# A change to a kernel

A Trainium2 kernel in Tile for eight cores. Each change is traced through the code before it is run; then its result is given, and at the end why.

## The reference

~~~python
import numpy as np
import jax
import jax.numpy as jnp
def _softmax(x, axis=-1):
    return jax.nn.softmax(x, axis=axis)
def _gelu(x):
    return jax.nn.gelu(x, approximate=True)
def _silu(x):
    return jax.nn.silu(x)
def _sigmoid(x):
    return jax.nn.sigmoid(x)
def _layernorm(x, axis=-1, eps=1e-05):
    m = jnp.mean(x, axis=axis, keepdims=True)
    v = jnp.var(x, axis=axis, keepdims=True)
    return (x - m) / jnp.sqrt(v + eps)
def _scatter_add(tgt, idx, src, axis=0):
    return tgt.at[idx].add(src)
def _segment_sum(src, seg, n):
    return jax.ops.segment_sum(src, seg, n)
kernel_name = 'mk_seq_postln_d1_jaxref_r8_422bff'
def setup_float32(seed: int=0):
    np.random.seed(seed)
    _w = jnp.asarray
    def _L0_attn_setup():
        import jax, jax.numpy as jnp
        import numpy as np
        B, T, C, R = (8, 128, 128, 64)
        EPS = 1e-05
        key = jax.random.key(0)
        ks = jax.random.split(key, 8)
        x = jax.random.normal(ks[0], (B, T, C), dtype=jnp.float32)
        W_attn = jax.random.normal(ks[1], (3 * C, C), dtype=jnp.float32) * 0.02
        W_proj = jax.random.normal(ks[2], (C, C), dtype=jnp.float32) * 0.02
        lora_attn_A = jax.random.normal(ks[3], (C, R), dtype=jnp.float32) * 0.02
        lora_attn_B = jax.random.normal(ks[4], (R, 3 * C), dtype=jnp.float32) * 0.02
        lora_proj_A = jax.random.normal(ks[5], (C, R), dtype=jnp.float32) * 0.02
        lora_proj_B = jax.random.normal(ks[6], (R, C), dtype=jnp.float32) * 0.02
        bn_gamma = jnp.ones((3 * C,), dtype=jnp.float32)
        bn_beta = jnp.zeros((3 * C,), dtype=jnp.float32)
        return {'x': x, 'W_attn': W_attn, 'W_proj': W_proj, 'lora_attn_A': lora_attn_A, 'lora_attn_B': lora_attn_B, 'lora_proj_A': lora_proj_A, 'lora_proj_B': lora_proj_B, 'bn_gamma': bn_gamma, 'bn_beta': bn_beta}
    _L0_attn_in = _L0_attn_setup()
    def _L0_ffn_setup():
        import jax, jax.numpy as jnp
        import numpy as np
        B, L, D = (4, 256, 128)
        E, K, S = (8, 2, 2)
        F = 176
        SCALE = 1.0
        INIT = 0.02
        def _swiglu(x, wg, wu, wd):
            return jax.nn.silu(x @ wg) * (x @ wu) @ wd
        key = jax.random.key(0)
        ks = jax.random.split(key, 8)
        return {'hidden_states': jax.random.normal(ks[0], (B, L, D), jnp.float32), 'gate_w': jax.random.normal(ks[1], (D, E), jnp.float32) * INIT, 'exp_gate': jax.random.normal(ks[2], (E, D, F), jnp.float32) * INIT, 'exp_up': jax.random.normal(ks[3], (E, D, F), jnp.float32) * INIT, 'exp_down': jax.random.normal(ks[4], (E, F, D), jnp.float32) * INIT, 'sh_gate': jax.random.normal(ks[5], (S, D, F), jnp.float32) * INIT, 'sh_up': jax.random.normal(ks[6], (S, D, F), jnp.float32) * INIT, 'sh_down': jax.random.normal(ks[7], (S, F, D), jnp.float32) * INIT}
    _L0_ffn_in = _L0_ffn_setup()
    _d = {'L0_attn_x': _L0_attn_in['x'], 'L0_attn_W_attn': _L0_attn_in['W_attn'], 'L0_attn_W_proj': _L0_attn_in['W_proj'], 'L0_attn_lora_attn_A': _L0_attn_in['lora_attn_A'], 'L0_attn_lora_attn_B': _L0_attn_in['lora_attn_B'], 'L0_attn_lora_proj_A': _L0_attn_in['lora_proj_A'], 'L0_attn_lora_proj_B': _L0_attn_in['lora_proj_B'], 'L0_attn_bn_gamma': _L0_attn_in['bn_gamma'], 'L0_attn_bn_beta': _L0_attn_in['bn_beta'], 'L0_ffn_gate_w': _L0_ffn_in['gate_w'], 'L0_ffn_exp_gate': _L0_ffn_in['exp_gate'], 'L0_ffn_exp_up': _L0_ffn_in['exp_up'], 'L0_ffn_exp_down': _L0_ffn_in['exp_down'], 'L0_ffn_sh_gate': _L0_ffn_in['sh_gate'], 'L0_ffn_sh_up': _L0_ffn_in['sh_up'], 'L0_ffn_sh_down': _L0_ffn_in['sh_down']}
    _x0 = _d['L0_attn_x']
    _d['L0_attn_x'] = jax.random.normal(jax.random.fold_in(jax.random.key(0), 1), (4, 512, 128), dtype=_x0.dtype)
    del _x0
    return _d
def reference_float32(L0_attn_x, L0_attn_W_attn, L0_attn_W_proj, L0_attn_lora_attn_A, L0_attn_lora_attn_B, L0_attn_lora_proj_A, L0_attn_lora_proj_B, L0_attn_bn_gamma, L0_attn_bn_beta, L0_ffn_gate_w, L0_ffn_exp_gate, L0_ffn_exp_up, L0_ffn_exp_down, L0_ffn_sh_gate, L0_ffn_sh_up, L0_ffn_sh_down):
    def _L0_attn_ref(x, W_attn, W_proj, lora_attn_A, lora_attn_B, lora_proj_A, lora_proj_B, bn_gamma, bn_beta):
        import jax, jax.numpy as jnp
        import numpy as np
        B, T, C, R = (8, 128, 128, 64)
        EPS = 1e-05
        Bb, Tt, Cc = x.shape
        Wm_attn = W_attn + (lora_attn_A @ lora_attn_B).reshape(W_attn.shape)
        xa = jnp.einsum('btc,dc->btd', x, Wm_attn)
        mean = xa.mean(axis=(0, 1))
        var = xa.var(axis=(0, 1))
        xa = (xa - mean) * jax.lax.rsqrt(var + EPS) * bn_gamma + bn_beta
        q, k, v = jnp.split(xa, 3, axis=-1)
        scale = 1.0 / jnp.sqrt(jnp.asarray(Cc, dtype=x.dtype))
        att = jnp.einsum('btc,bsc->bts', q, k) * scale
        causal = jnp.tril(jnp.ones((Tt, Tt), dtype=bool))
        att = jnp.where(causal[None, :, :], att, -jnp.inf)
        att = jax.nn.softmax(att, axis=-1)
        y = jnp.einsum('bts,bsc->btc', att, v)
        y = jnp.einsum('btc,dc->btd', y, W_proj)
        Wm_proj = W_proj + (lora_proj_A @ lora_proj_B).reshape(W_proj.shape)
        y = jnp.einsum('btc,dc->btd', y, Wm_proj)
        return y
    def _L0_ffn_ref(hidden_states, gate_w, exp_gate, exp_up, exp_down, sh_gate, sh_up, sh_down):
        import jax, jax.numpy as jnp
        import numpy as np
        B, L, D = (4, 256, 128)
        E, K, S = (8, 2, 2)
        F = 176
        SCALE = 1.0
        INIT = 0.02
        def _swiglu(x, wg, wu, wd):
            return jax.nn.silu(x @ wg) * (x @ wu) @ wd
        Bx, Lx, Dx = hidden_states.shape
        x = hidden_states.reshape(-1, Dx)
        T = x.shape[0]
        shared = jnp.zeros_like(x)
        for i in range(sh_gate.shape[0]):
            shared = shared + _swiglu(x, sh_gate[i], sh_up[i], sh_down[i])
        logits = x @ gate_w
        probs = jax.nn.softmax(logits.astype(jnp.float32), axis=-1)
        w, sel = jax.lax.top_k(probs, K)
        w = w / jnp.sum(w, axis=-1, keepdims=True)
        w = w.astype(hidden_states.dtype)
        Wte = jnp.zeros((T, exp_gate.shape[0]), hidden_states.dtype)
        Wte = Wte.at[jnp.arange(T)[:, None], sel].add(w)
        routed = jnp.zeros_like(x)
        for e in range(exp_gate.shape[0]):
            routed = routed + Wte[:, e:e + 1] * _swiglu(x, exp_gate[e], exp_up[e], exp_down[e])
        out = shared + SCALE * routed
        return out.reshape(Bx, Lx, Dx)
    x = L0_attn_x
    x = _layernorm(x + _L0_attn_ref(x, L0_attn_W_attn, L0_attn_W_proj, L0_attn_lora_attn_A, L0_attn_lora_attn_B, L0_attn_lora_proj_A, L0_attn_lora_proj_B, L0_attn_bn_gamma, L0_attn_bn_beta), axis=-1)
    x = _layernorm(x + _L0_ffn_ref(x, L0_ffn_gate_w, L0_ffn_exp_gate, L0_ffn_exp_up, L0_ffn_exp_down, L0_ffn_sh_gate, L0_ffn_sh_up, L0_ffn_sh_down), axis=-1)
    return x
_drawn_inputs = setup_float32
def setup_float32(seed=0):
    import zlib
    import numpy as np
    out = dict(_drawn_inputs(seed))
    spreads = {'L0_attn_bn_gamma': (1.0, 0.6), 'L0_attn_bn_beta': (0.0, 0.8)}
    factors = {'L0_attn_W_attn': 5.357,
     'L0_attn_W_proj': 4.666,
     'L0_attn_lora_attn_A': 8.0,
     'L0_attn_lora_attn_B': 8.0,
     'L0_attn_lora_proj_A': 8.0,
     'L0_attn_lora_proj_B': 8.0,
     'L0_ffn_gate_w': 8.0,
     'L0_ffn_exp_gate': 8.0,
     'L0_ffn_exp_up': 8.0,
     'L0_ffn_exp_down': 8.0,
     'L0_ffn_sh_gate': 5.932,
     'L0_ffn_sh_up': 5.907,
     'L0_ffn_sh_down': 5.878}
    for name, (base, spread) in spreads.items():
        noise = np.random.default_rng([zlib.crc32(name.encode()), seed]).standard_normal(out[name].shape)
        drawn = base * np.exp(spread * noise) if base else spread * noise
        out[name] = jnp.asarray(drawn.astype(out[name].dtype))
    for name, factor in factors.items():
        out[name] = (out[name] * factor).astype(out[name].dtype)
    return out
def setup_inputs():
    return {k: jnp.asarray(v).astype(jnp.bfloat16) for k, v in setup_float32(0).items()}
def reference(**inputs):
    out = reference_float32(**{k: v.astype(jnp.float32) for k, v in inputs.items()})
    return jax.tree.map(lambda v: v.astype(jnp.bfloat16), out)
~~~

## The kernel

This version passes the check below.

~~~python
from contextlib import ExitStack
import ml_dtypes
import numpy as np
import concourse.bass as bass
from concourse import mybir
from concourse.libnrt import (
    PhysicalAddress,
    get_dma_mask_from_physical,
    logical_to_physical_core_id,
)
F32 = mybir.dt.float32
F32R = mybir.dt.float32r
BF16 = mybir.dt.bfloat16
ALU = mybir.AluOpType
ACTF = mybir.ActivationFunctionType
AX = mybir.AxisListType
POOL = mybir.EngineType.Pool
NEG = -1.0e30
EPS = 1e-5
def input_shard_spec():
    return {}
def kernel(tc, ins, outs):
    nc = tc.nc
    P = 128
    N_TOK = 2048
    E = P + 8
    x = ins["L0_attn_x"]
    out = outs[0]
    sc = 1.0 / float(np.sqrt(128.0))
    tri = np.arange(P)
    strict = np.where(tri[None, :] < tri[:, None], 0.0, NEG)
    incl = np.where(tri[None, :] <= tri[:, None], 0.0, NEG)
    mask_tab = nc.inline_tensor(np.stack([strict, incl]).astype(ml_dtypes.bfloat16), name="mask_tab")
    with ExitStack() as ctx:
        cp = ctx.enter_context(tc.tile_pool(name="const", bufs=1))
        wk = ctx.enter_context(tc.tile_pool(name="work", bufs=2))
        ps = ctx.enter_context(tc.tile_pool(name="ps", bufs=8, space=bass.MemoryType.PSUM))
        ctx.enter_context(tc.manual_schedule())
        def psum(shape, dtype=F32):
            return ps.tile(shape, dtype, tag="ps", name="ps")
        def sb(shape, dtype, name):
            return cp.tile(shape, dtype, name=name)
        mm = nc.tensor.matmul
        xs = sb([P, 8, 258], BF16, "xs")
        nc.vector.memset(xs[:, :, 0:1], 1.0)
        nc.vector.memset(xs[:, :, 257:258], 1.0)
        dummy = sb([P, 2], F32, "dummy")
        nc.vector.memset(dummy[:], 0.0)
        nc.scalar.preload_act_table_set("natural_log_exp_and_others")
        warm = sb([P, 512], BF16, "warm")
        nc.vector.memset(warm[:], 0.0)
        A1 = sb([P, 64], BF16, "A1")
        B1 = sb([64, 384], BF16, "B1")
        W3 = sb([P, 3, P], BF16, "W3")
        xv = x[:, :, :].flatten().rearrange("(p n c) -> p n c", p=P, n=8)
        nc.gpsimd.dma_start(out=B1[:], in_=ins["L0_attn_lora_attn_B"][:, :])
        nc.sync.dma_start(out=A1[:], in_=ins["L0_attn_lora_attn_A"][:, :])
        nc.sync.dma_start(out=W3[:], in_=ins["L0_attn_W_attn"][:, :].rearrange("(i t) c -> i t c", t=3))
        for m in range(0, 8, 2):
            nc.sync.dma_start(out=xs[:, m:m + 2, 1:257], in_=xv[:, m:m + 2, :])
        pid_a = nc.scalar.partition_id()
        bq = pid_a // 2
        hq = pid_a % 2
        xk = sb([P, 2, 2, P], BF16, "xk")
        xb = x[:, :, :].rearrange("b (h p j) c -> b h p j c", h=2, j=2)
        own = xb[bass.ds(bq, 1), :, :, bass.ds(hq, 1), :].rearrange("b h p j c -> p (b h j) c")
        oth = xb[bass.ds(bq, 1), :, :, bass.ds(1 - hq, 1), :].rearrange("b h p j c -> p (b h j) c")
        hold = sb([P, 1], BF16, "hold")
        nc.scalar.copy(hold[:], A1[:, 0:1])
        nc.scalar.dma_start(out=xk[:, :, 0, :], in_=own)
        nc.scalar.dma_start(out=xk[:, :, 1, :], in_=oth)
        mask = sb([P, 4, P], BF16, "mask")
        nc.scalar.dma_start(
            out=mask[:, 3, :], in_=mask_tab[bass.ds(hq, 1), :, :].rearrange("o p s -> p (o s)")
        )
        ident = sb([P, P], BF16, "ident")
        nc.gpsimd.memset(ident[:], 1.0)
        nc.gpsimd.affine_select(
            out=ident[:], in_=ident[:], compare_op=ALU.is_equal, fill=0.0, base=0, pattern=[[-1, P]],
            channel_multiplier=1,
        )
        A2 = sb([P, 64], BF16, "A2")
        B2 = sb([64, P], BF16, "B2")
        Wp = sb([P, P], BF16, "Wp")
        gbr = sb([6, P], BF16, "gbr")
        gw = sb([P, 8], BF16, "gw")
        nc.sync.dma_start(out=gbr[0:3, :], in_=ins["L0_attn_bn_gamma"][:].rearrange("(b j) -> b j", j=P))
        nc.sync.dma_start(out=gbr[3:6, :], in_=ins["L0_attn_bn_beta"][:].rearrange("(b j) -> b j", j=P))
        nc.gpsimd.dma_start(out=gw[:], in_=ins["L0_ffn_gate_w"][:, :])
        nc.gpsimd.dma_start(out=A2[:], in_=ins["L0_attn_lora_proj_A"][:, :])
        nc.gpsimd.dma_start(out=B2[:], in_=ins["L0_attn_lora_proj_B"][:, :])
        nc.gpsimd.dma_start(out=Wp[:], in_=ins["L0_attn_W_proj"][:, :])
        wg = sb([P, 1408 + 384], BF16, "wg")
        wu = sb([P, 1408 + 384], BF16, "wu")
        wd = sb([P, 14, P], BF16, "wd")
        pid_s = nc.sync.partition_id()
        mhalf = sb([P, 2], F32, "mhalf")
        nc.vector.memset(mhalf[:], -0.5)
        epst = sb([P, 1], F32, "epst")
        nc.vector.memset(epst[:], EPS)
        identf = sb([P, P], F32, "identf")
        nc.vector.memset(mask[:, 0:3, :], 0.0)
        nc.vector.memset(wg[:, 1760:1792], 0.0)
        nc.vector.memset(wu[:, 1760:1792], 0.0)
        nc.vector.memset(wd[96:128, 13, :], 0.0)
        nc.vector.tensor_copy(identf[:], ident[:])
        identr = sb([P, P], F32R, "identr")
        nc.vector.tensor_copy(identr[:], ident[:])
        cent = sb([P, E], BF16, "cent")
        nc.vector.tensor_scalar(cent[:, 0:P], ident[:], -1.0 / P, None, ALU.add)
        nc.gpsimd.affine_select(
            out=mask[:, 2, :], in_=mask[:, 2, :], compare_op=ALU.is_ge, fill=NEG, base=0, pattern=[[-1, P]],
            channel_multiplier=1,
        )
        warm_ps = psum([P, 512])
        def keep_warm(n, cols=512):
            for _ in range(n):
                mm(warm_ps[:, 0:cols], lhsT=warm[:, 0:P], rhs=warm[:, 0:cols], start=True, stop=True)
        keep_warm(3)
        keep_warm(1, 256)
        near = [sb([P, 3, 2, P], BF16, f"near{h}") for h in range(2)]
        far = [sb([P, 2, P], BF16, f"far{h}") for h in range(2)]
        cc = ctx.enter_context(
            tc.collective(
                replica_groups=[list(range(8))], shared_outs=[t[:] for t in near + far], sems=4
            )
        )
        m2_ps = psum([P, 130])
        mm(m2_ps[:], lhsT=warm[:, 0:P], rhs=warm[:, 0:130], start=True, stop=False)
        at_ps = psum([64, P], BF16)
        nc.tensor.transpose(at_ps[:], A1[:], ident[:])
        AT = sb([64, P], BF16, "AT")
        nc.vector.tensor_copy(AT[:], at_ps[:])
        wt_ps = psum([P, 384])
        wt3 = wt_ps[:].rearrange("c (i t) -> c t i", t=3)
        for s in range(3):
            mm(wt3[:, s, :], lhsT=W3[:, s, :], rhs=ident[:], start=(s == 0), stop=False)
        for s in range(3):
            mm(wt3[:, s, :], lhsT=B1[:, s * P:(s + 1) * P], rhs=AT[:], start=False, stop=(s == 2))
        WT = sb([P, 384], F32, "WT")
        nc.vector.tensor_copy(WT[:], wt_ps[:])
        WTh = sb([P, 256], BF16, "WTh")
        nc.scalar.copy(WTh[:], WT[:, 0:256])
        WTl = sb([P, 256], BF16, "WTl")
        nc.vector.tensor_sub(WTl[:], WT[:, 0:256], WTh[:])
        gb_ps = psum([P, 6], BF16)
        gb = sb([P, 2, 3], F32, "gb")
        cst = sb([P, 2], F32, "cst")
        gks = sb([P, 1], F32, "gks")
        for m in range(8):
            mm(m2_ps[:, 0:129], lhsT=xs[:, m, 1:129], rhs=xs[:, m, 0:129], start=False, stop=False)
            mm(m2_ps[:, 1:130], lhsT=xs[:, m, 129:257], rhs=xs[:, m, 129:258], start=False, stop=(m == 7))
        m2 = sb([P, 130], F32, "m2")
        nc.vector.tensor_scalar(m2[:], m2_ps[:], 1.0 / N_TOK, None, ALU.mult)
        wm_ps = psum([P, 3, P])
        for b in range(3):
            nc.tensor.transpose(wm_ps[:, b, :], WT[:, b * P:(b + 1) * P], identf[:])
        cg_ps = psum([P, 8])
        mm(cg_ps[:], lhsT=cent[:, 0:P], rhs=gw[:], start=True, stop=True)
        Wqk = sb([P, 2, P], F32, "Wqk")
        nc.scalar.copy(Wqk[:], wm_ps[:, 0:2, :])
        Wv = sb([P, P], F32, "Wv")
        Wm = [Wqk[:, 0, :], Wqk[:, 1, :], Wv[:]]
        xt_ps = psum([P, 4, P], BF16)
        for h in range(2):
            for o in range(2):
                nc.tensor.transpose(xt_ps[:, 2 * h + o, :], xk[:, h, o, :], ident[:])
        cg = sb([P, 8], F32, "cg")
        A2f = sb([P, 64], F32, "A2f")
        nc.gpsimd.tensor_copy(A2f[:], A2[:])
        nc.vector.tensor_copy(cg[:], cg_ps[:])
        st_ps = [psum([P, 130]) for _ in range(3)]
        for b in range(2):
            mm(st_ps[b][:], lhsT=WT[:, b * P:(b + 1) * P], rhs=m2[:], start=True, stop=True)
        a2_ps = psum([64, E])
        mm(a2_ps[:, 0:P], lhsT=A2[:], rhs=cent[:, 0:P], start=True, stop=True)
        mm(a2_ps[:, P:E], lhsT=A2f[:], rhs=cg[:], start=True, stop=True)
        nc.tensor.transpose(gb_ps[:], gbr[:], ident[0:6, 0:6])
        mm(st_ps[2][:], lhsT=WT[:, 2 * P:3 * P], rhs=m2[:], start=True, stop=True)
        xkT = sb([P, 2, 2, P], BF16, "xkT")
        nc.scalar.copy(xkT[:].rearrange("c h o p -> c (h o) p"), xt_ps[:])
        nc.scalar.copy(Wv[:], wm_ps[:, 2, :])
        A2T = sb([64, E], F32, "A2T")
        B2f = sb([64, P], F32, "B2f")
        pace = sb([P, 1], BF16, "pace")
        nc.scalar.copy(A2T[:], a2_ps[:])
        nc.gpsimd.tensor_copy(pace[:], xk[:, 1, 1, 0:1])
        Wpf = sb([P, P], F32, "Wpf")
        nc.gpsimd.tensor_copy(Wpf[:], Wp[:])
        nc.gpsimd.tensor_copy(B2f[:], B2[:])
        nc.gpsimd.tensor_copy(wg[:, 1408:1409], pace[:])
        cgh = cent[:, P:E]
        cgl = sb([P, 8], BF16, "cgl")
        nc.gpsimd.tensor_copy(cgh, cg[:])
        nc.gpsimd.tensor_sub(cgl[:], cg[:], cgh)
        for w, shn in ((wg, "L0_ffn_sh_gate"), (wu, "L0_ffn_sh_up")):
            nc.sync.dma_start(
                out=w[:, 1408:1760].rearrange("c (s f) -> c s f", s=2),
                in_=ins[shn][:, :, :].rearrange("s c f -> c s f"),
            )
        for w, exn in ((wg, "L0_ffn_exp_gate"), (wu, "L0_ffn_exp_up")):
            nc.sync.dma_start(
                out=w[:, 0:1408].rearrange("c (e f) -> c e f", e=8),
                in_=ins[exn][:, :, :].rearrange("e c f -> c e f"),
            )
        shd = ins["L0_ffn_sh_down"][:, :, :].rearrange("s f d -> (s f) d")
        nc.sync.dma_start(out=wd[:, 11:13, :], in_=shd[0:256, :].rearrange("(k p) d -> p k d", p=P))
        nc.sync.dma_start(out=wd[0:96, 13, :], in_=shd[256:352, :])
        nc.sync.dma_start(
            out=wd[:, 0:11, :],
            in_=ins["L0_ffn_exp_down"][:, :, :].flatten().rearrange("(p k d) -> p k d", p=P, k=11),
        )
        q_ps = psum([P, 2, P])
        mm(q_ps[:], lhsT=WTh[:, 0:P], rhs=xkT[:, :, 0, :], start=True, stop=False)
        mm(q_ps[:], lhsT=WTl[:, 0:P], rhs=xkT[:, :, 0, :], start=False, stop=True)
        k_ps = [psum([P, 2, P]) for _ in range(2)]
        def keys(h):
            mm(k_ps[h][:], lhsT=WTh[:, P:2 * P], rhs=xkT[:, h, :, :], start=True, stop=False)
            mm(k_ps[h][:], lhsT=WTl[:, P:2 * P], rhs=xkT[:, h, :, :], start=False, stop=True)
        wpt_ps = psum([P, E])
        mm(wpt_ps[:, 0:P], lhsT=Wp[:], rhs=cent[:, 0:P], start=True, stop=False)
        mm(wpt_ps[:, P:E], lhsT=Wpf[:], rhs=cg[:], start=False, stop=False)
        mm(wpt_ps[:], lhsT=B2f[:], rhs=A2T[:], start=False, stop=True)
        keys(0)
        keys(1)
        nmean = sb([P, 3], F32, "nmean")
        msq = sb([P, 3], F32, "msq")
        ex2 = sb([P, 3], F32, "ex2")
        var = sb([P, 3], F32, "var")
        rst = sb([P, 3], F32, "rst")
        junk = [sb([P, P], F32, f"junk{b}") for b in range(3)]
        def second(b):
            nc.vector.tensor_tensor_reduce(
                out=junk[b][:], in0=st_ps[b][:, 1:129], in1=Wm[b], scale=1.0, scalar=EPS, op0=ALU.mult,
                op1=ALU.add, accum_out=ex2[:, b:b + 1],
            )
        def first(b):
            nc.vector.tensor_reduce(
                out=nmean[:, b:b + 1], in_=st_ps[b][:, 0:130:129], axis=AX.X, op=ALU.add, negate=True
            )
        def variance(b):
            nc.vector.tensor_scalar(
                var[:, b:b + 1], ex2[:, b:b + 1], msq[:, b:b + 1], EPS, ALU.subtract, ALU.max
            )
        second(0)
        first(0)
        first(1)
        second(1)
        nc.vector.tensor_mul(msq[:, 0:2], nmean[:, 0:2], nmean[:, 0:2])
        nc.vector.tensor_copy(gb[:].rearrange("p a b -> p (a b)"), gb_ps[:])
        variance(0)
        variance(1)
        nc.vector.tensor_scalar(gks[:], gb[:, 0, 1:2], sc, None, ALU.mult)
        first(2)
        second(2)
        nc.vector.tensor_mul(msq[:, 2:3], nmean[:, 2:3], nmean[:, 2:3])
        nc.vector.tensor_mul(cst[:, 0:1], gks[:], gb[:, 0, 0:1])
        nc.vector.tensor_mul(cst[:, 1:2], gks[:], gb[:, 1, 0:1])
        variance(2)
        qc = sb([P, 2, P], F32, "qc")
        lnv = sb([P, 2], F32, "lnv")
        nc.scalar.activation(lnv[:], var[:, 0:2], ACTF.Ln)
        nc.scalar.activation(qc[:, 0, :], q_ps[:, 0, :], ACTF.Identity, bias=nmean[:, 0:1], scale=1.0)
        nc.scalar.activation(rst[:, 0:2], lnv[:], ACTF.Exp, scale=-0.5)
        c10 = sb([P, 2], F32, "c10")
        nc.gpsimd.tensor_tensor(rst[:, 2:3], var[:, 2:3], mhalf[:, 0:1], ALU.pow)
        WpT = sb([P, E], F32, "WpT")
        nc.scalar.copy(WpT[:], wpt_ps[:])
        kT = sb([P, 2, 2 * P], F32, "kT")
        nc.scalar.copy(kT[:, 0, :], k_ps[0][:].rearrange("c o p -> c (o p)"))
        nc.scalar.activation(qc[:, 1, :], q_ps[:, 1, :], ACTF.Identity, bias=nmean[:, 0:1], scale=1.0)
        nc.scalar.copy(kT[:, 1, :], k_ps[1][:].rearrange("c o p -> c (o p)"))
        s0_ps = psum([P, 2, P])
        s1_ps = psum([P, 4, P])
        mm(s0_ps[:], lhsT=ident[:], rhs=mask[:, 2:4, :], start=True, stop=False)
        nc.vector.scalar_tensor_tensor(
            out=c10[:, 0:1], in0=rst[:, 0:1], scalar=rst[:, 1:2], in1=cst[:, 0:1], op0=ALU.mult, op1=ALU.mult
        )
        nc.vector.tensor_mul(c10[:, 1:2], rst[:, 1:2], cst[:, 1:2])
        qs = [sb([P, P], F32, "qs0"), sb([P, P], F32, "qs1")]
        nc.vector.tensor_scalar(qs[0][:], qc[:, 0, :], c10[:, 0:1], c10[:, 1:2], ALU.mult, ALU.add)
        nc.scalar.activation(qs[1][:], qc[:, 1, :], ACTF.Identity, bias=c10[:, 1:2], scale=c10[:, 0:1])
        MT = sb([P, E], F32, "MT")
        mt_ps = psum([P, E])
        mm(mt_ps[:], lhsT=Wpf[:], rhs=WpT[:], start=True, stop=True)
        mm(s1_ps[:], lhsT=ident[:], rhs=mask[:], start=True, stop=False)
        av = sb([P, 2], F32, "av")
        aMT = sb([P, E], F32, "aMT")
        bbc = sb([P, P], F32, "bbc")
        nc.vector.scalar_tensor_tensor(
            out=aMT[:], in0=mt_ps[:], scalar=rst[:, 2:3], in1=gb[:, 0, 2:3].to_broadcast([P, E]), op0=ALU.mult,
            op1=ALU.mult,
        )
        nc.vector.tensor_mul(av[:, 0:1], rst[:, 2:3], gb[:, 0, 2:3])
        nc.scalar.copy(MT[:], mt_ps[:])
        nc.vector.scalar_tensor_tensor(
            out=av[:, 1:2], in0=nmean[:, 2:3], scalar=av[:, 0:1], in1=gb[:, 1, 2:3], op0=ALU.mult, op1=ALU.add
        )
        mm(s0_ps[:], lhsT=qs[0][:], rhs=kT[:, 0, :], start=False, stop=True)
        g_ps = psum([P, E])
        mm(g_ps[:], lhsT=Wv[:], rhs=aMT[:], start=True, stop=True)
        mm(s1_ps[:], lhsT=qs[1][:], rhs=kT[:], start=False, stop=True)
        Gh = sb([P, E], BF16, "Gh")
        Gl = sb([P, E], BF16, "Gl")
        xG = sb([P, 4, E], F32, "xG")
        xres = sb([P, 2, E], F32, "xres")
        nmax = [sb([P, 1], F32, f"nmax{h}") for h in range(2)]
        p_sb = [sb([P, 2 * h + 2, P], F32R, f"p{h}") for h in range(2)]
        lsum = [sb([P, 1], F32, f"lsum{h}") for h in range(2)]
        rl = [sb([P, 1], F32, f"rl{h}") for h in range(2)]
        pT = [sb([P, 2, P], F32, "pT0"), sb([P, 4, P], F32, "pT1")]
        z1 = [sb([P, E], F32, "z10"), sb([P, E], F32, "z11")]
        def flat(t):
            return t[:].rearrange("t a s -> t (a s)")
        def peak(h, s_ps):
            nc.vector.reduce_max(nmax[h][:], flat(s_ps), axis=AX.X, negate=True)
        def soften(h, s_ps):
            nc.scalar.activation(
                p_sb[h][:], s_ps[:], ACTF.Exp, bias=nmax[h][:], scale=1.0, accum_out=lsum[h][:]
            )
        def flip(h, i, copy):
            for a in range(2):
                nc.tensor.transpose(pt_ps[h + i][:, a, :], p_sb[h][:, 2 * i + a, :], identr[:])
            copy(pT[h][:, 2 * i:2 * i + 2, :], pt_ps[h + i][:])
        def mix(h, o_ps, blocks):
            for a in blocks:
                mm(o_ps[:], lhsT=pT[h][:, a, :], rhs=xG[:, a, :], start=(a == 0), stop=(a == 2 * h + 1))
        def residual(h, o_ps):
            nc.vector.scalar_tensor_tensor(
                out=z1[h][:], in0=o_ps[:], scalar=rl[h][:], in1=xres[:, h, :], op0=ALU.mult, op1=ALU.add
            )
        peak(0, s0_ps)
        nc.vector.tensor_copy(bbc[:], av[:, 1:2].to_broadcast([P, P]))
        nc.scalar.copy(Gh[:], g_ps[:])
        soften(0, s0_ps)
        nc.vector.tensor_sub(Gl[:], g_ps[:], Gh[:])
        peak(1, s1_ps)
        pt_ps = [psum([P, 2, P], F32R) for _ in range(3)]
        flip(0, 0, nc.scalar.copy)
        xg_ps = [psum([P, 2, E]) for _ in range(2)]
        for i in range(2):
            for o in range(2):
                for part, g in enumerate((Gh, Gl)):
                    mm(xg_ps[i][:, o, :], lhsT=xkT[:, i, o, :], rhs=g[:], start=(part == 0), stop=(part == 1))
        nc.scalar.copy(xG[:, 0:2, :], xg_ps[0][:])
        nc.vector.tensor_copy(xG[:, 2:4, :], xg_ps[1][:])
        r_ps = [psum([P, E]), None]
        def centred(h):
            mm(r_ps[h][:], lhsT=xkT[:, h, 0, :], rhs=cent[:], start=True, stop=False)
            mm(r_ps[h][:, P:E], lhsT=xkT[:, h, 0, :], rhs=cgl[:], start=False, stop=False)
            mm(r_ps[h][:], lhsT=bbc[:], rhs=MT[:], start=False, stop=True)
        centred(0)
        soften(1, s1_ps)
        o0_ps = psum([P, E])
        mix(0, o0_ps, range(2))
        nc.vector.reciprocal(rl[0][:], lsum[0][:])
        nc.vector.tensor_copy(xres[:, 0, :], r_ps[0][:])
        residual(0, o0_ps)
        flip(1, 0, nc.scalar.copy)
        x1 = [sb([P, P], F32, f"x1{h}") for h in range(2)]
        x1T = [sb([P, P], BF16, f"x1T{h}") for h in range(2)]
        nm = [sb([P, 1], F32, f"nm{h}") for h in range(2)]
        sq = [sb([P, P], F32, f"sq{h}") for h in range(2)]
        ve = [sb([P, 1], F32, f"ve{h}") for h in range(2)]
        rs = [sb([P, 1], F32, f"rs{h}") for h in range(2)]
        m8 = [sb([P, 8], F32, f"m8{h}") for h in range(2)]
        nmr = [sb([P, 1], F32, f"nmr{h}") for h in range(2)]
        th = [sb([P, 8], F32, f"th{h}") for h in range(2)]
        sel = [sb([P, 8], F32, f"sel{h}") for h in range(2)]
        wx = [sb([P, 8, 16], BF16, f"wx{h}") for h in range(2)]
        def power(h):
            nc.vector.tensor_tensor_reduce(
                out=sq[h][:], in0=z1[h][:, 0:P], in1=z1[h][:, 0:P], scale=1.0 / P, scalar=EPS, op0=ALU.mult,
                op1=ALU.add, accum_out=ve[h][:],
            )
        def rsqrt(h):
            nc.gpsimd.tensor_tensor(rs[h][:], ve[h][:], mhalf[:, 0:1], ALU.pow)
        def turn(src):
            t_ps = psum([P, P])
            nc.tensor.transpose(t_ps[:], src[:], identf[:])
            return t_ps
        def normal(h):
            nc.vector.tensor_scalar(x1[h][:], z1[h][:, 0:P], rs[h][:], None, ALU.mult)
        groups = [(11, 3), (0, 4), (4, 3), (7, 3), (10, 1)]
        def project(w, h, gi):
            c0, n = groups[gi]
            dst = psum([P, n, P])
            for k in range(n):
                ch = c0 + k
                if ch < 11:
                    lhsT = w[:, 0:1408].rearrange("c (p k) -> c k p", k=11)[:, ch, :]
                else:
                    lhsT = w[:, 1408 + (ch - 11) * P:1408 + (ch - 10) * P]
                mm(dst[:, k, :], lhsT=lhsT, rhs=x1T[h][:], start=True, stop=True)
            return dst
        def act(h, gi, g_ps):
            n = groups[gi][1]
            sg = wk.tile([P, 4, P], BF16, name="sg", bufs=8)
            nc.scalar.activation(sg[:, 0:n, :], g_ps[:], ACTF.Silu)
            return sg
        def weigh(eng, h, gi, sg, wb):
            c0, n = groups[gi]
            if c0 == 11:
                return sg
            sw = wk.tile([P, 4, P], BF16, name="sw", bufs=8)
            eng.tensor_mul(sw[:, 0:n, :], sg[:, 0:n, :], wb[:].unsqueeze(1).to_broadcast([P, n, P]))
            return sw
        def lift(h, gi, u_ps):
            c0, n = groups[gi]
            us = wk.tile([P, 4, P], BF16, name="us", bufs=8)
            nc.scalar.copy(us[:, 0:n, :], u_ps[:])
            return us
        def gated(h, gi, sw, u):
            n = groups[gi][1]
            hh = wk.tile([P, 4, P], BF16, name="hh", bufs=8)
            nc.vector.tensor_mul(hh[:, 0:n, :], sw[:, 0:n, :], u[:, 0:n, :])
            return hh
        def down(h, gi, hh, y_ps, last):
            c0, n = groups[gi]
            for k in range(n):
                mm(
                    y_ps, lhsT=hh[:, k, :], rhs=wd[:, c0 + k, :], start=False,
                    stop=(last and k == n - 1),
                )
        def send():
            for arm in tc.SwitchCoreId([POOL], n=128):
                r = arm.logical % 8
                base = arm.logical - r
                dst_phys = logical_to_physical_core_id(base, arm.node_id_4)
                if r:
                    pa = PhysicalAddress.from_phys(dst_phys, node_id=arm.node_id_4)
                    for h in range(2):
                        slot = far[h][:, r - 6, :] if r >= 6 else near[h][:, r // 2, r % 2, :]
                        cc.remote_dma(
                            slot, near[h][:, 0, 0, :], remote_sem=cc.sems[2 * h + (r >= 6)],
                            pid=pa.pnc, routing_id=pa.rid,
                            dma_engine_mask=get_dma_mask_from_physical(arm.pa.phys, dst_phys),
                        )
                else:
                    cc.wait_entry_barrier(synchronizes=[])
                    def lanes(ranks):
                        return sum(
                            get_dma_mask_from_physical(
                                logical_to_physical_core_id(base + rr, arm.node_id_4), dst_phys
                            ).bit_count()
                            for rr in ranks
                        )
                    for h in range(2):
                        cc.wait_inc(cc.sems[2 * h], lanes(range(1, 6)), acquire=[near[h][:]])
                        cc.wait_inc(cc.sems[2 * h + 1], lanes(range(6, 8)), acquire=[far[h][:]])
        y2_ps = [psum([P, 256]), psum([P, 256])]
        lgs = [z1[h][:, P:E] for h in range(2)]
        wbs = [y2_ps[h][:, 128:256] for h in range(2)]
        def top2(h):
            nc.vector.max(m8[h][:], lgs[h])
        def midpoint(h):
            nc.gpsimd.tensor_scalar(nm[h][:], m8[h][:, 0:1], m8[h][:, 1:2], -0.5, ALU.add, ALU.mult)
        def shifted(h):
            nc.gpsimd.tensor_mul(nmr[h][:], nm[h][:], rs[h][:])
        def squash(h):
            nc.scalar.activation(th[h][:], lgs[h], ACTF.Tanh, bias=nmr[h][:], scale=rs[h][:])
        def chosen(h):
            nc.vector.tensor_scalar(sel[h][:], lgs[h], m8[h][:, 1:2], 0.5, ALU.is_ge, ALU.mult)
        def weights(h):
            nc.vector.scalar_tensor_tensor(
                out=wx[h][:], in0=th[h][:].unsqueeze(2).to_broadcast([P, 8, 16]), scalar=1.0,
                in1=sel[h][:].unsqueeze(2).to_broadcast([P, 8, 16]), op0=ALU.add, op1=ALU.mult,
            )
        def spread(h):
            mm(wbs[h], lhsT=wx[h][:].rearrange("t e r -> t (e r)"), rhs=ident[:], start=True, stop=True)
        wb = [sb([P, P], BF16, f"wb{h}") for h in range(2)]
        gt, up, sg, us, sw, hh, flipped = {}, {}, {}, {}, {}, {}, {}
        def gate(*i):
            gt[i] = project(wg, *i)
        def rise(*i):
            up[i] = project(wu, *i)
        def silu(*i):
            sg[i] = act(*i, gt[i])
        def carry(*i):
            us[i] = lift(*i, up[i])
        def spin(*i, eng=nc.vector):
            sw[i] = weigh(eng, *i, sg[i], wb[i[0]])
        def join(*i):
            hh[i] = gated(*i, sw.get(i, sg[i]), us.get(i, up[i]))
        def fall(*i, last=False):
            down(*i, hh[i], y2_ps[i[0]][:, 0:P], last)
        def seed(h):
            mm(y2_ps[h][:, 0:P], lhsT=x1T[h][:], rhs=ident[:], start=True, stop=False)
        lst = [sb([P, 6], F32, f"lst{h}") for h in range(2)]
        lmv = [sb([P, 2], F32, f"lmv{h}") for h in range(2)]
        lrs = [sb([P, 1], F32, f"lrs{h}") for h in range(2)]
        def sums(h):
            nc.vector.bn_stats(lst[h][:], y2_ps[h][:, 0:P])
        def moments(h):
            nc.vector.bn_aggr(lmv[h][:], lst[h][:])
        def preload():
            nc.scalar.activation(dummy[:, 1:2], dummy[:, 1:2], ACTF.Sqrt)
        def root(h):
            nc.scalar.activation(lsd[h][:], lmv[h][:, 1:2], ACTF.Sqrt, bias=epst[:], scale=1.0)
        def invert(h):
            nc.vector.reciprocal(lrs[h][:], lsd[h][:])
        lsd = [sb([P, 1], F32, f"lsd{h}") for h in range(2)]
        yc = [sb([P, P], F32, f"yc{h}") for h in range(2)]
        def drop(h, eng):
            if eng is nc.scalar:
                eng.activation(yc[h][:], y2_ps[h][:, 0:P], ACTF.Identity, bias=lmv[h][:, 0:1], scale=-1.0)
            else:
                eng.tensor_scalar(yc[h][:], y2_ps[h][:, 0:P], lmv[h][:, 0:1], -1.0, ALU.subtract, ALU.mult)
        def finish(h):
            nc.vector.tensor_scalar(near[h][:, 0, 0, :], yc[h][:], lrs[h][:], -1.0, ALU.mult, ALU.mult)
        nc.scalar.activation(dummy[:, 1:2], dummy[:, 1:2], ACTF.Silu)
        power(0)
        rsqrt(0)
        flip(1, 1, nc.vector.tensor_copy)
        r_ps[1] = psum([P, E])
        centred(1)
        nc.vector.tensor_copy(xres[:, 1, :], r_ps[1][:])
        nc.vector.reciprocal(rl[1][:], lsum[1][:])
        top2(0)
        midpoint(0)
        shifted(0)
        o1_ps = psum([P, E])
        mix(1, o1_ps, range(4))
        normal(0)
        flipped["x", 0] = turn(x1[0])
        chosen(0)
        residual(1, o1_ps)
        nc.scalar.copy(x1T[0][:], flipped["x", 0][:])
        power(1)
        gate(0, 4)
        rsqrt(1)
        gate(0, 0)
        top2(1)
        midpoint(1)
        squash(0)
        silu(0, 4)
        gate(0, 1)
        rise(0, 0)
        weights(0)
        silu(0, 0)
        spread(0)
        chosen(1)
        silu(0, 1)
        normal(1)
        shifted(1)
        gate(0, 3)
        nc.vector.tensor_copy(wb[0][:], wbs[0])
        gate(0, 2)
        rise(0, 3)
        flipped["x", 1] = turn(x1[1])
        rise(0, 4)
        spin(0, 4, eng=nc.gpsimd)
        silu(0, 3)
        join(0, 0)
        nc.vector.tensor_copy(x1T[1][:], flipped["x", 1][:])
        spin(0, 1, eng=nc.gpsimd)
        squash(1)
        join(0, 4)
        spin(0, 3)
        rise(0, 2)
        gate(1, 3)
        weights(1)
        silu(0, 2)
        rise(0, 1)
        gate(1, 2)
        spread(1)
        carry(0, 2)
        seed(0)
        gate(1, 1)
        join(0, 3)
        silu(1, 3)
        fall(0, 0)
        nc.scalar.copy(wb[1][:], wbs[1])
        join(0, 1)
        spin(0, 2, eng=nc.gpsimd)
        silu(1, 2)
        silu(1, 1)
        rise(1, 3)
        gate(1, 0)
        silu(1, 0)
        spin(1, 3)
        join(0, 2)
        fall(0, 4)
        rise(1, 1)
        gate(1, 4)
        rise(1, 0)
        rise(1, 2)
        spin(1, 2, eng=nc.gpsimd)
        join(1, 3)
        fall(0, 1)
        join(1, 0)
        silu(1, 4)
        seed(1)
        carry(1, 1)
        spin(1, 1, eng=nc.gpsimd)
        fall(0, 3)
        join(1, 2)
        fall(0, 2, last=True)
        fall(1, 3)
        sums(0)
        spin(1, 4, eng=nc.gpsimd)
        join(1, 1)
        rise(1, 4)
        fall(1, 2)
        preload()
        fall(1, 0)
        moments(0)
        root(0)
        fall(1, 1)
        join(1, 4)
        fall(1, 4, last=True)
        invert(0)
        drop(0, nc.scalar)
        sums(1)
        finish(0)
        moments(1)
        root(1)
        drop(1, nc.vector)
        invert(1)
        finish(1)
        send()
        ov = out[:, :, :].rearrange("b (h p j) c -> h p b (j c)", h=2, j=2)
        for h in range(2):
            nc.sync.dma_start(
                out=ov[h][:, 0:3, :], in_=near[h][:].rearrange("p b j c -> p b (j c)"), cond=(pid_s == 0)
            )
            nc.scalar.dma_start(
                out=ov[h][:, 3, :], in_=far[h][:].rearrange("p j c -> p (j c)"), cond=(pid_a == 0)
            )
~~~

## The check

Each version is built for the chip and then run in the instruction-level simulator with its race detector on. The run must end, and the outputs must be finite and agree with the reference within bounds. A version can fail by a data race, a semaphore race, a deadlock, NaN or inf, wrong values, a read of memory that it has not written, or a refusal by the build. The simulator fills memory that was never written with NaN and refuses most reads of bytes that still belong to an earlier tile. Tile gives a tile its slot at its first write; tiles of one tag take their slots in the order in which the code first writes them, while other ready work may be reordered; a deadlock over slots is found when the kernel is built.

## Change 1, to the kernel above

~~~diff
--- before.py
+++ after.py
@@ -524,98 +524,86 @@
         normal(0)
         flipped["x", 0] = turn(x1[0])
         chosen(0)
+        nc.scalar.copy(x1T[0][:], flipped["x", 0][:])
         residual(1, o1_ps)
-        nc.scalar.copy(x1T[0][:], flipped["x", 0][:])
+        squash(0)
         power(1)
-        gate(0, 4)
         rsqrt(1)
+        top2(1)
+        weights(0)
+        midpoint(1)
         gate(0, 0)
-        top2(1)
-        midpoint(1)
-        squash(0)
-        silu(0, 4)
+        chosen(1)
+        normal(1)
         gate(0, 1)
         rise(0, 0)
-        weights(0)
+        spread(0)
+        gate(0, 3)
         silu(0, 0)
-        spread(0)
-        chosen(1)
+        shifted(1)
+        gate(0, 2)
         silu(0, 1)
-        normal(1)
-        shifted(1)
-        gate(0, 3)
         nc.vector.tensor_copy(wb[0][:], wbs[0])
-        gate(0, 2)
+        join(0, 0)
+        flipped["x", 1] = turn(x1[1])
+        rise(0, 1)
         rise(0, 3)
-        flipped["x", 1] = turn(x1[1])
-        rise(0, 4)
-        spin(0, 4, eng=nc.gpsimd)
         silu(0, 3)
-        join(0, 0)
+        squash(1)
+        silu(0, 2)
         nc.vector.tensor_copy(x1T[1][:], flipped["x", 1][:])
         spin(0, 1, eng=nc.gpsimd)
-        squash(1)
-        join(0, 4)
+        gate(1, 2)
+        gate(1, 3)
         spin(0, 3)
-        rise(0, 2)
-        gate(1, 3)
         weights(1)
-        silu(0, 2)
-        rise(0, 1)
-        gate(1, 2)
         spread(1)
-        carry(0, 2)
-        seed(0)
+        join(0, 3)
+        gate(1, 0)
         gate(1, 1)
-        join(0, 3)
-        silu(1, 3)
-        fall(0, 0)
-        nc.scalar.copy(wb[1][:], wbs[1])
-        join(0, 1)
         spin(0, 2, eng=nc.gpsimd)
         silu(1, 2)
+        join(0, 1)
+        rise(0, 2)
+        rise(1, 2)
+        nc.scalar.copy(wb[1][:], wbs[1])
+        silu(1, 3)
+        spin(1, 2)
         silu(1, 1)
+        silu(1, 0)
+        spin(1, 3, eng=nc.gpsimd)
         rise(1, 3)
-        gate(1, 0)
-        silu(1, 0)
-        spin(1, 3)
         join(0, 2)
-        fall(0, 4)
         rise(1, 1)
-        gate(1, 4)
+        seed(0)
+        carry(1, 3)
+        fall(0, 3)
+        spin(1, 1, eng=nc.gpsimd)
+        seed(1)
+        join(1, 2)
         rise(1, 0)
-        rise(1, 2)
-        spin(1, 2, eng=nc.gpsimd)
         join(1, 3)
+        fall(0, 2)
         fall(0, 1)
+        fall(0, 0, last=True)
+        fall(1, 2)
+        fall(1, 3)
         join(1, 0)
-        silu(1, 4)
-        seed(1)
         carry(1, 1)
-        spin(1, 1, eng=nc.gpsimd)
-        fall(0, 3)
-        join(1, 2)
-        fall(0, 2, last=True)
-        fall(1, 3)
+        preload()
+        join(1, 1)
         sums(0)
-        spin(1, 4, eng=nc.gpsimd)
-        join(1, 1)
-        rise(1, 4)
-        fall(1, 2)
-        preload()
-        fall(1, 0)
         moments(0)
         root(0)
-        fall(1, 1)
-        join(1, 4)
-        fall(1, 4, last=True)
+        fall(1, 0)
+        drop(0, nc.scalar)
+        fall(1, 1, last=True)
+        sums(1)
         invert(0)
-        drop(0, nc.scalar)
-        sums(1)
-        finish(0)
         moments(1)
         root(1)
-        drop(1, nc.vector)
+        drop(1, nc.scalar)
+        finish(0)
         invert(1)
         finish(1)
         send()
~~~

### Trace

1. The diff is one hunk, inside the tail schedule after `chosen(0)`.
   - Start: `nc.scalar.copy(x1T[0]...)` moves above `residual(1, o1_ps)`. `squash(0)`, `weights(0)`, `top2(1)`, `midpoint(1)`, `chosen(1)` and `normal(1)` move earlier. `gate(0, 4)` and `silu(0, 4)` go.
   - Middle: the calls for groups 0 to 3 of both halves are reordered (tag "ps", and tags sg, sw, us, hh). `rise(0, 4)`, `spin(0, 4, ...)` and `join(0, 4)` go. `carry(0, 2)` goes and `carry(1, 3)` comes. `spin(1, 2)` becomes a vector call and `spin(1, 3)` a gpsimd call.
   - End: `fall(0, 4)`, `gate(1, 4)`, `silu(1, 4)`, `spin(1, 4, ...)`, `rise(1, 4)`, `join(1, 4)` and `fall(1, 4, last=True)` go. `last=True` moves to `fall(0, 0)` and `fall(1, 1)`. `drop(1, ...)` moves to scalar.
   - Nothing outside the hunk is altered, so `groups` and `project` keep their text. The hunk shrinks from 98 lines to 86. Twelve group-4 calls go, and one carry is swapped for another, which matches the count.

2. Early routing of half 0. Does `squash(0)` read anything not yet produced? It reads `lgs[0]`, `nmr[0]` and `rs[0]`. `shifted(0)` and `rsqrt(0)` are both written above the hunk. `weights(0)` reads `th[0]`, from the moved `squash(0)`, and `sel[0]`, from `chosen(0)` above it. `spread(0)` follows and reads `wx[0]`. Every producer precedes its reader.

3. Routing of half 1. The order is `residual(1)`, `power(1)`, `rsqrt(1)`, `top2(1)`, `midpoint(1)`, `chosen(1)`, `normal(1)`, `shifted(1)`, turn, `squash(1)`, copy to `x1T[1]`, `weights(1)`, `spread(1)`. `shifted(1)` needs `nm[1]` and `rs[1]`, both written earlier. `gate(1, 2)` is the first reader of `x1T[1]` and comes after its copy. This closes.

4. PSUM slots: can the eight slots of tag "ps" run out? Counting tiles first written whose last access is still to come:
   - At the hunk's start `o1_ps` and the turned `x1[0]` are live. Both are released by the copy and `residual(1)`, leaving 0.
   - `gate(0,0)` 1, `gate(0,1)` 2, `rise(0,0)` 3, `spread(0)` takes `y2_ps[0]` 4, `gate(0,3)` 5. `silu(0,0)` releases to 4, `gate(0,2)` 5, `silu(0,1)` 4, `join(0,0)` 3.
   - The turn of `x1[1]` 4, `rise(0,1)` 5, `rise(0,3)` 6. `silu(0,3)` and `silu(0,2)` bring it to 4, and the `x1T[1]` copy to 3.
   - `gate(1,2)` 4, `gate(1,3)` 5, `spread(1)` takes `y2_ps[1]` 6, `join(0,3)` 5, `gate(1,0)` 6, `gate(1,1)` 7.
   - `silu(1,2)` 6, `join(0,1)` 5, `rise(0,2)` 6, `rise(1,2)` 7. The three silus of half 1 bring it to 4.
   - `rise(1,3)` 5, `join(0,2)` 4, `rise(1,1)` 5, `carry(1,3)` 4, `join(1,2)` 3, `rise(1,0)` 4, then only releases.

   The peak is 7 of 8, and each slot wait points at an access written earlier in the code. No slot cycle forms.

5. SBUF work tags at `bufs=8`: sg now gets 4 tiles per half, 8 in all. sw gets 6, hh 8 and us 2. No tag wraps.

6. Operands of each join, since `join` takes `sw.get(i, sg[i])` and `us.get(i, up[i])`.
   - `join(0,0)`: sg and `up[0,0]`, written.
   - `join(0,3)`: `spin(0,3)` and `rise(0,3)` come earlier.
   - `join(0,1)`: `spin(0,1)` comes after `silu(0,1)` and after the `wb[0]` copy.
   - `join(0,2)`: `spin(0,2)` and `rise(0,2)` come earlier. Without the carry the vector multiply reads u from PSUM, its only PSUM input, which the Trainium skill's PSUM page allows for VectorE.
   - `join(1,2)`: `spin(1,2)` follows the `wb[1]` copy and `silu(1,2)`.
   - `join(1,3)`: `spin(1,3)` on gpsimd reads SBUF only, and `carry(1,3)` has filled `us`.
   - `join(1,0)` and `join(1,1)`: `rise(1,0)` and `carry(1,1)` precede them.

   No name is looked up before it is bound, and no `(h, 4)` key is used any more.

7. Accumulation in `y2_ps`. `spread(h)` writes columns 128:256 with `start=True`, and `seed(h)` later writes 0:128 with `start=True`. Does seed's clear damage `wbs[h]`? The PSUM page of the Trainium skill says the clear touches written-bits, not data, and the `wb[h]` copies also come earlier in the code. Falls of half 0 run 3, 2, 1, 0 after `seed(0)`. Falls of half 1 run 2, 3, 0, 1 after `seed(1)`. Each set ends with `last=True` and only then does `sums(h)` read. The group opens and closes correctly.

8. Tail. `drop(0, nc.scalar)` and `drop(1, nc.scalar)` compute mean minus y, and `finish` multiplies by `lrs` and -1, so the sign is right. `invert(0)` precedes `finish(0)`, and `invert(1)` precedes `finish(1)`. The last Silu, `silu(1, 0)`, precedes `preload()`. `send()` still follows both finishes.

9. Coverage of the feed-forward: do the remaining four groups cover all 14 chunks of `wd`? The unchanged line is `groups = [(11, 3), (0, 4), (4, 3), (7, 3), (10, 1)]`. Indices 0 to 3 cover chunks 11-13, 0-3, 4-6 and 7-9. Chunk 10 belongs only to index 4, and every call with index 4 has been deleted in both halves. Other calls use `groups[gi]` with gi at most 3, so none reaches chunk 10, and `wd[:, 10, :]` is never multiplied.

10. What chunk 10 holds. `project` views the 1408 expert columns as `"c (p k) -> c k p", k=11`, so chunk 10 is columns 10, 21, 32, ... up to 1407, 128 in number. With 176 = 16 × 11 columns per expert, that is 16 hidden features of each of the eight experts. They are real data, not the zero padding, which lies in columns 1760:1792 and in rows 96:128 of `wd[:, 13, :]`. The reference sums all 176 features of each chosen expert.

11. Size of the loss. Expert weights have spread 0.02 × 8 = 0.16, and rows of `x1` have unit variance, so gate and up values are near 0.16·√128 ≈ 1.8. With silu near 1.2 rms, a hidden value is near 2. Sixteen missing features give about √16 · 2 · 0.16 ≈ 1.3 per chosen expert, or about 0.9 after two weights near one half. The sum of residual, shared and routed parts before the last layernorm has a spread near 4. The missing part is therefore around a fifth of the output spread, on essentially every token. That is far above bfloat16 rounding. The check's exact bounds are not printed, but an error of this size would not fit a usable one.

12. Weighing. Slots, lookups, ordering and accumulation groups close in steps 2 to 8, so the build and the run are expected to finish with finite outputs. The fault of steps 9 to 11 is certain on every schedule: one eleventh of the routed features is left out because the calls of group 4 were removed while `groups` was not regrouped. The forecast is finite but wrong values.

Verdict before the run: it gives wrong values (chance of passing: 4 in 100).

### Result

The version gave wrong values.

~~~text
AssertionError: relative error 2.972075e-01 > 2e-2
assert 0.2972075244292608 < 0.02
~~~

## Trying a fix

Steps 9 to 11 found it: `relative error 2.972075e-01 > 2e-2` is the missing chunk 10, which only `(10, 1)` in `groups` names, while change 1 deletes every call with index 4. The four groups still called must cover chunks 0 to 10, keeping the new schedule.

~~~diff
--- before.py
+++ after.py
@@ -382,5 +382,5 @@
         def normal(h):
             nc.vector.tensor_scalar(x1[h][:], z1[h][:, 0:P], rs[h][:], None, ALU.mult)
-        groups = [(11, 3), (0, 4), (4, 3), (7, 3), (10, 1)]
+        groups = [(11, 3), (0, 4), (4, 4), (8, 3)]
         def project(w, h, gi):
             c0, n = groups[gi]
~~~

Indices 0 to 3 now cover chunks 11-13, 0-3, 4-7 and 8-10, all 14 once, and every index has its `fall` in both halves. Group 2 grows to four chunks: 4 × 128 fp32 is 2 KiB, exactly one PSUM bank, and the SBUF work tiles already have four. Tile counts and slot order stay, so the peak of 7 holds. The remaining risk is a fault hidden behind the value error, such as a race, which seems small since the run reached the comparison. Chance of passing: 95 in 100.

The patched version passed the check.

The pass confirms that regrouping restores the missing features within the bound, with the shortened schedule kept; the patched version was not run on a chip. The patch cures the fault and adds no wait or tile. It gives up nothing of the change. Another place would be the twelve deleted calls, but putting them back would undo that part of the change.

## Why change 1 failed

The deciding rule comes from the code: the indices still called must together visit each of the 14 chunks once, in `gate`, `rise` and `fall` alike. In the first kernel the same `groups` line was safe because all three ran on index 4 for both halves. With the repaired line, 3 + 4 + 4 + 3 = 14, and a group of four fills 512 fp32 columns, the one-bank limit of the Trainium skill's PSUM page.

On a chip. The failing version would omit the same products and return the same wrong result (not run).

The trace in hindsight. The forecast was right, by the real cause. Step 9 decided it by setting the unchanged `groups` line against the indices still called.

Recounted: a peak of 7 "ps" tiles of 8; sg 8, sw 6, hh 8 and us 2; last column 10 + 11 · 127 = 1407; twelve deleted calls. The deciding steps that hold are 9 and 10.

Step 11 is an estimate: "around a fifth of the output spread" lies below the measured 0.297. It takes both top-2 weights as one half, which gives the smallest sum of squares, and the check's error formula is not printed.

The result shows that the failing version built and ran to a comparison. The patched version passes with the new schedule unchanged, so in the simulator the reordering of steps 2 to 8 is clean.

To carry over. When a change deletes calls that walk a table of chunk groups, expand every remaining index into its chunk range and check that the ranges still cover each chunk exactly once, the unedited table included.
